# A change to a kernel

A Trainium2 kernel in Tile for eight cores. Each change is traced through the code before it is run; then its result is given, and at the end why.

## The inputs

From the reference program:

~~~python
kernel_name = 'mk_adj_resnorm_d4_adj_128_a78b43'
~~~

The reference program's inputs, by name, type and shape, before any split over the cores:

~~~text
x: bfloat16 [32, 512, 128]
adj: bfloat16 [512, 512]
L0_gnn_q: bfloat16 [128, 128]
L0_gnn_k: bfloat16 [128, 128]
L0_gnn_v: bfloat16 [128, 128]
L1_gnn_Wi: bfloat16 [128, 128]
L1_gnn_bi: bfloat16 [128]
L1_gnn_We: bfloat16 [256, 1]
L1_gnn_be: bfloat16 [1]
L1_gnn_Wn: bfloat16 [256, 128]
L1_gnn_bn: bfloat16 [128]
L1_gnn_Wm: bfloat16 [256, 128]
L1_gnn_bm: bfloat16 [128]
L2_gnn_weight: bfloat16 [3, 1, 128, 128]
L2_gnn_bias: bfloat16 [1, 1, 128]
L3_gnn_w3_w: bfloat16 [128, 256]
L3_gnn_w3_b: bfloat16 [128]
L3_gnn_u3_w: bfloat16 [128, 128]
L3_gnn_u3_b: bfloat16 [128]
L3_gnn_w4_w: bfloat16 [128, 256]
L3_gnn_w4_b: bfloat16 [128]
L3_gnn_w5_w: bfloat16 [128, 256]
L3_gnn_w5_b: bfloat16 [128]
L3_gnn_u5_w: bfloat16 [128, 128]
L3_gnn_u5_b: bfloat16 [128]
~~~

## The kernel

This version passes the check below.

~~~python
import math
from concourse import mybir
from concourse.libnrt import PhysicalAddress, get_dma_mask_from_physical, logical_to_physical_core_id
from concourse.masks import make_identity
ALU = mybir.AluOpType
ACT = mybir.ActivationFunctionType
F32 = mybir.dt.float32
F16 = mybir.dt.float16
BF16 = mybir.dt.bfloat16
NB = 4
P = 128
C = 4
N = 512
EPS = 1e-5
SKEW = 3
def input_shard_spec():
    return {"x": (("core_a", "core_b", "hbm"), None, None)}
def kernel(tc, ins, outs):
    nc = tc.nc
    out = outs[0]
    import contextlib
    with contextlib.ExitStack() as ctx:
        const = ctx.enter_context(tc.sbuf_pool(name="const", bufs=1))
        keep = ctx.enter_context(tc.sbuf_pool(name="keep", bufs=1))
        work = ctx.enter_context(tc.sbuf_pool(name="work", bufs=1))
        psum = ctx.enter_context(tc.psum_pool(name="psum", bufs=1))
        def psB(dtype=F32, b=3):
            return psum.tile([P, 512], dtype, name=f"psB{b}", tag=f"B{b}", bufs=2)
        idb = const.tile([P, P], BF16, name="idb")
        make_identity(nc, idb[:])
        idh = const.tile([P, P], F16, name="idh")
        nc.vector.tensor_copy(idh[:], idb[:])
        ones = const.tile([P, P], F16, name="ones")
        nc.vector.memset(ones[:], 1.0)
        half = const.tile([P, P], F16, name="half")
        nc.vector.memset(half[:], 0.5)
        neghalf = const.tile([P, 4], F32, name="neghalf")
        nc.vector.memset(neghalf[:], -0.5)
        sel = const.tile([P, P], BF16, name="sel")
        nc.gpsimd.memset(sel[:], 0.0)
        nc.gpsimd.memset(sel[0:1], 1.0)
        def load(name, src, shape, eng):
            t = const.tile(shape, BF16, name=name)
            eng.dma_start(out=t[:], in_=src)
            return t
        def load_x(b, eng):
            t = keep.tile([P, C, P], BF16, name=f"xb{b}")
            eng.dma_start(out=t[:], in_=ins["x"][b].rearrange("(p c) d -> p c d", c=C))
            return t
        xb = [None] * NB
        q_s = load("q_s", ins["L0_gnn_q"][:, :], [P, P], nc.sync)
        k_s = load("k_s", ins["L0_gnn_k"][:, :], [P, P], nc.scalar)
        xb[0] = load_x(0, nc.sync)
        xb[1] = load_x(1, nc.scalar)
        v_s = load("v_s", ins["L0_gnn_v"][:, :], [P, P], nc.scalar)
        adjb = load("adjb", ins["adj"][:, :].rearrange("(p c) m -> p c m", c=C), [P, C, N], nc.sync)
        xb[2] = load_x(2, nc.sync)
        xb[3] = load_x(3, nc.sync)
        bias_b = const.tile([P, 8], BF16, name="bias_b")
        cols = ["L1_gnn_bi", "L1_gnn_bn", "L3_gnn_w3_b", "L3_gnn_u3_b", "L3_gnn_w4_b", "L3_gnn_w5_b", "L3_gnn_u5_b"]
        def load_col(i):
            nc.gpsimd.dma_start(out=bias_b[:, i : i + 1], in_=ins[cols[i]][:].unsqueeze(1))
        Wi = load("Wi", ins["L1_gnn_Wi"][:, :], [P, P], nc.sync)
        for i in range(7):
            load_col(i)
        nc.gpsimd.dma_start(out=bias_b[:, 7:8], in_=ins["L1_gnn_be"][:].partition_broadcast(P))
        We = load("We", ins["L1_gnn_We"][:, :].rearrange("(t p) o -> p (t o)", p=P), [P, 2], nc.sync)
        Wn = load("Wn", ins["L1_gnn_Wn"][:, :].rearrange("(t p) o -> p t o", p=P), [P, 2, P], nc.sync)
        Wm = load("Wm", ins["L1_gnn_Wm"][:, :].rearrange("(t p) o -> p t o", p=P), [P, 2, P], nc.sync)
        bm = const.tile([P, P], BF16, name="bm")
        nc.sync.dma_start(out=bm[:], in_=ins["L1_gnn_bm"][:].partition_broadcast(P))
        W2 = load("W2", ins["L2_gnn_weight"][:, :, :, :].rearrange("k a c d -> c (k a) d"), [P, 3, P], nc.sync)
        b2 = const.tile([P, P], BF16, name="b2")
        nc.sync.dma_start(
            out=b2[:], in_=ins["L2_gnn_bias"][:, :, :].rearrange("a b d -> (a b d)").partition_broadcast(P)
        )
        w3 = load("w3", ins["L3_gnn_w3_w"][:, :], [P, 256], nc.sync)
        w4 = load("w4", ins["L3_gnn_w4_w"][:, :], [P, 256], nc.sync)
        w5 = load("w5", ins["L3_gnn_w5_w"][:, :], [P, 256], nc.sync)
        u3 = load("u3", ins["L3_gnn_u3_w"][:, :], [P, P], nc.sync)
        u5 = load("u5", ins["L3_gnn_u5_w"][:, :], [P, P], nc.sync)
        def transpose_to(dst, src, ident, dt):
            ps = psB(dt)
            nc.tensor.transpose(ps[:, 0:P], src, ident)
            nc.vector.tensor_copy(dst, ps[:, 0:P])
        qT = const.tile([P, P], BF16, name="qT")
        kT = const.tile([P, P], BF16, name="kT")
        M = const.tile([P, P], F16, name="M")
        adjT = const.tile([P, C, N], BF16, name="adjT")
        hm = const.tile([P, C, N], F16, name="hm")
        We_rep = const.tile([P, P], BF16, name="We_rep")
        bf = const.tile([P, 8], F32, name="bf")
        be = bf[:, 7:8]
        b1 = const.tile([P, 2], F32, name="b1")
        nb = const.tile([P, 2], F32, name="nb")
        bm1 = const.tile([P, P], F32, name="bm1")
        deg = const.tile([P, C], F32, name="deg")
        dv = const.tile([P, C], F32, name="dv")
        dg = const.tile([P, C, P], F16, name="dg")
        AhT = const.tile([P, C, N], F16, name="AhT")
        WA = const.tile([P, P], F16, name="WA")
        WB = const.tile([P, P], F16, name="WB")
        WC = const.tile([P, P], F16, name="WC")
        tw = const.tile([P, P], F32, name="tw")
        tw2 = const.tile([P, P], F32, name="tw2")
        G3 = const.tile([P, 3, P], F16, name="G3")
        u3T = const.tile([P, P], BF16, name="u3T")
        u5T = const.tile([P, P], BF16, name="u5T")
        b_zr = const.tile([P, 4], F32, name="b_zr")
        def prep_qk():
            transpose_to(qT[:], q_s[:], idb[:], BF16)
            transpose_to(kT[:], k_s[:], idb[:], BF16)
            ps = psB()
            nc.tensor.matmul(ps[:, 0:P], lhsT=qT[:], rhs=kT[:], start=True, stop=True)
            nc.vector.tensor_scalar(M[:], ps[:, 0:P], 1.0 / (8.0 * math.sqrt(128.0)), None, ALU.mult)
        def prep_adj():
            for m in range(C):
                ps = psB(BF16)
                for c in range(C):
                    nc.tensor.transpose(ps[:, c * P : (c + 1) * P], adjb[:, c, m::4], idb[:])
                nc.vector.tensor_copy(adjT[:, m, :], ps[:])
        def prep_rest():
            nc.vector.tensor_copy(bf[:], bias_b[:])
            nc.vector.tensor_scalar(b1[:], bf[:, 0:2], 1.0, None, ALU.add)
            nc.vector.tensor_scalar(nb[:], bf[:, 0:2], -1.0, None, ALU.mult)
            nc.vector.tensor_copy(We_rep[:], We[:, 1:2].to_broadcast([P, P]))
            yield
            nc.vector.tensor_scalar(hm[:], adjT[:], 0.0, 0.005, ALU.is_equal, ALU.mult)
            nc.vector.tensor_add(hm[:], hm[:], adjT[:])
            yield
            ps = psB()
            nc.tensor.matmul(ps[:, 0:P], lhsT=ones[:], rhs=Wm[:, 0], start=True, stop=True)
            nc.vector.tensor_sub(bm1[:], bm[:], ps[:, 0:P])
            yield
            ps = psB()
            for c in range(C):
                for m in range(C):
                    nc.tensor.matmul(
                        ps[:, c : c + 1], lhsT=adjT[:, m, c * P : (c + 1) * P], rhs=ones[:, 0:1],
                        start=m == 0, stop=m == C - 1,
                    )
            nc.vector.tensor_copy(deg[:], ps[:, 0:C])
            nc.gpsimd.tensor_tensor(dv[:], deg[:], neghalf[:], ALU.pow)
            yield
            for c in range(C):
                nc.vector.tensor_scalar(dg[:, c], idh[:], dv[:, c : c + 1], None, ALU.mult)
            for m in range(C):
                ps = psB()
                for c in range(C):
                    nc.tensor.matmul(
                        ps[:, c * P : (c + 1) * P], lhsT=adjb[:, c, m::4], rhs=dg[:, c], start=True, stop=True
                    )
                nc.scalar.activation(AhT[:, m], ps[:], ACT.Copy, scale=dv[:, m : m + 1])
                yield
            nc.gpsimd.tensor_tensor(tw[:], W2[:, 0], W2[:, 1], ALU.add)
            nc.gpsimd.tensor_tensor(WA[:], tw[:], W2[:, 2], ALU.add)
            nc.gpsimd.tensor_scalar(tw2[:], W2[:, 2], -4.0, None, ALU.mult)
            nc.gpsimd.tensor_tensor(WB[:], tw2[:], W2[:, 1], ALU.subtract)
            nc.gpsimd.tensor_scalar(WC[:], W2[:, 2], 2.0, None, ALU.mult)
            yield
            for i, w in enumerate((w3, w4, w5)):
                ps = psB()
                nc.tensor.matmul(ps[:, 0:P], lhsT=w[:, 0:P], rhs=idb[:], start=True, stop=False)
                nc.tensor.matmul(ps[:, 0:P], lhsT=w[:, P : 2 * P], rhs=idb[:], start=False, stop=True)
                nc.vector.tensor_copy(G3[:, i], ps[:, 0:P])
                yield
            transpose_to(u3T[:], u3[:], idb[:], BF16)
            transpose_to(u5T[:], u5[:], idb[:], BF16)
            nc.vector.tensor_add(b_zr[:, 0:1], bf[:, 2:3], bf[:, 3:4])
            nc.vector.tensor_add(b_zr[:, 1:2], bf[:, 4:5], bf[:, 3:4])
            nc.vector.tensor_add(b_zr[:, 2:3], bf[:, 5:6], bf[:, 6:7])
            yield
        def ck(t, c):
            return t[:, c * P : (c + 1) * P]
        def copy_a(dst, src):
            nc.scalar.activation(dst, src, ACT.Copy)
        def layer_norm(b, s, dst):
            st = work.tile([P, C, 3], F32, name=f"st{b}")
            for h in range(2):
                nc.vector.bn_stats(
                    st[:, 2 * h : 2 * h + 2].rearrange("p j k -> p (j k)"),
                    s[:, 2 * h : 2 * h + 2].rearrange("p j d -> p d j"),
                )
            yield
            ve = work.tile([P, C], F32, name=f"ve{b}")
            rs = work.tile([P, C], F32, name=f"rs{b}")
            nm = work.tile([P, 1], F32, name=f"nm{b}")
            nc.gpsimd.tensor_scalar(ve[:], st[:, :, 2], 1.0 / P, EPS, ALU.mult, ALU.add)
            nc.gpsimd.tensor_tensor(rs[:], ve[:], neghalf[:], ALU.pow)
            nc.gpsimd.tensor_scalar(nm[:], st[:, 3, 1:2], rs[:, 3:4], -1.0, ALU.mult, ALU.mult)
            yield
            nc.scalar.activation(dst[:, 3], s[:, 3], ACT.Identity, bias=nm[:], scale=rs[:, 3:4])
            for c in (2, 0, 1):
                eng = nc.gpsimd if c == 2 else nc.vector
                eng.tensor_scalar(dst[:, c], s[:, c], st[:, c, 1:2], rs[:, c : c + 1], ALU.subtract, ALU.mult)
            yield
        def to_feature(b, dst, src, ident=None, dt=F16):
            ps = psB(dt, b)
            for c in range(C):
                nc.tensor.transpose(ck(ps, c), src[:, c], (ident or idh)[:])
            nc.vector.tensor_copy(dst[:], ps[:])
        def elu_plus_1(b, dst, ps, neg_bias, bias_plus_1):
            u = work.tile([P, N], F16, name=f"elu_u{b}", tag=f"d{b}")
            nc.scalar.activation(u[:], ps[:], ACT.Relu, bias=neg_bias, scale=-1.0)
            e = work.tile([P, N], F16, name=f"elu_e{b}", tag=f"b{b}")
            nc.scalar.activation(e[:], u[:], ACT.Exp, scale=-1.0)
            nc.vector.scalar_tensor_tensor(dst[:], ps[:], bias_plus_1, e[:], ALU.add, ALU.max)
        def weighted(b, pairs, src):
            halves = []
            for h in range(2):
                ps = psB(F32, b).rearrange("p (c f) -> p c f", c=2)
                for j in range(2):
                    for m in range(C):
                        nc.tensor.matmul(
                            ps[:, j, 0:129], lhsT=ck(pairs[:, m], 2 * h + j), rhs=src[:, m], start=m == 0, stop=m == C - 1
                        )
                halves.append(ps)
            return halves
        fin = keep.tile([P, NB, C, P], BF16, name="fin")
        def batch(b):
            xT = work.tile([P, N], BF16, name=f"xT{b}", tag=f"a{b}")
            to_feature(b, xT, xb[b], idb, BF16)
            if b == 0:
                prep_qk()
            yield
            YT = work.tile([P, N], F16, name=f"YT{b}", tag=f"b{b}")
            ps = psB(F32, b)
            nc.tensor.matmul(ps[:], lhsT=M[:], rhs=xT[:], start=True, stop=True)
            copy_a(YT[:], ps[:])
            yield
            th = work.tile([P, C, N], F16, name=f"th{b}", tag=f"T{b}")
            if b == 0:
                prep_adj()
            E = work.tile([P, C, N], F16, name=f"E{b}")
            for m in range(C):
                ps = psB(F32, b)
                nc.tensor.matmul(ps[:], lhsT=ck(xT, m), rhs=YT[:], start=True, stop=True)
                nc.scalar.activation(th[:, m], ps[:], ACT.Tanh)
                if m % 2:
                    nc.scalar.activation(E[:, m - 1 : m + 1], th[:, m - 1 : m + 1], ACT.Exp, scale=8.0)
                    nc.vector.tensor_mul(E[:, m - 1 : m + 1], E[:, m - 1 : m + 1], adjT[:, m - 1 : m + 1])
                    yield
            xv = work.tile([P, C, 129], F16, name=f"xv{b}", tag=f"p{b}")
            nc.gpsimd.memset(xv[:, :, 128:129], 1.0)
            ps = psB(F32, b)
            for c in range(C):
                nc.tensor.matmul(ck(ps, c), lhsT=ck(xT, c), rhs=v_s[:], start=True, stop=True)
            copy_a(xv[:, :, 0:P], ps[:].rearrange("p (c d) -> p c d", c=C))
            yield
            halves = weighted(b, E, xv)
            rec = work.tile([P, C], F32, name=f"rec{b}")
            s = work.tile([P, C, P], F32, name=f"s{b}")
            for h, ps in enumerate(halves):
                nc.vector.reciprocal(rec[:, 2 * h : 2 * h + 2], ps[:, :, 128])
                for j in range(2):
                    c = 2 * h + j
                    nc.vector.scalar_tensor_tensor(
                        s[:, c], ps[:, j, 0:P], rec[:, c : c + 1], xb[b][:, c], ALU.mult, ALU.add
                    )
            yield
            x1 = work.tile([P, C, P], F16, name=f"x1_{b}")
            yield from layer_norm(b, s, x1)
            x1T = work.tile([P, N], F16, name=f"x1T{b}", tag=f"a{b}")
            to_feature(b, x1T, x1)
            x1b = work.tile([P, C, P], F32, name=f"x1b{b}")
            nc.gpsimd.tensor_tensor(x1b[:], x1[:], bm1[:].unsqueeze(1).to_broadcast([P, C, P]), ALU.add)
            yield
            xhT = work.tile([P, N], F16, name=f"xhT{b}", tag=f"c{b}")
            ps = psB(F32, b)
            nc.tensor.matmul(ps[:], lhsT=Wi[:], rhs=x1T[:], start=True, stop=True)
            elu_plus_1(b, xhT, ps, nb[:, 0:1], b1[:, 0:1])
            nc.vector.tensor_scalar(xhT[:], xhT[:], -1.0, None, ALU.add)
            yield
            ps = psB(F32, b)
            for c in range(C):
                nc.tensor.matmul(ps[:, c : c + 1], lhsT=ck(xhT, c), rhs=We[:, 0:1], start=True, stop=True)
            asb = work.tile([P, C], F32, name=f"asb{b}")
            nc.vector.tensor_scalar(asb[:], ps[:, 0:C], be, 0.5, ALU.add, ALU.mult)
            pt = psB(F32, b)
            nc.tensor.matmul(pt[:], lhsT=We_rep[:], rhs=xhT[:], start=True, stop=True)
            e = work.tile([P, C, N], F16, name=f"e{b}", tag=f"T{b}")
            for c in range(C):
                nc.scalar.activation(e[:, c], pt[:], ACT.Tanh, bias=asb[:, c : c + 1], scale=0.5)
            yield
            P1 = work.tile([P, C, P], F16, name=f"P1{b}", tag=f"p{b}")
            ps = psB(F32, b)
            for c in range(C):
                nc.tensor.matmul(ck(ps, c), lhsT=ck(xhT, c), rhs=Wn[:, 0], start=True, stop=True)
            nc.scalar.activation(P1[:], ps[:].rearrange("p (c d) -> p c d", c=C), ACT.Copy, scale=0.5)
            yield
            pr = psB(F32, b)
            pa = psB(F32, b)
            for h in range(2):
                eh = e[:, 2 * h : 2 * h + 2]
                nc.vector.tensor_scalar(eh, eh, 1.0, None, ALU.add)
                nc.vector.tensor_mul(eh, eh, hm[:, 2 * h : 2 * h + 2])
                for m in (2 * h, 2 * h + 1):
                    nc.tensor.matmul(pr[:], lhsT=half[:], rhs=e[:, m], start=m == 0, stop=m == C - 1)
                    nc.tensor.matmul(pa[:], lhsT=P1[:, m], rhs=e[:, m], start=m == 0, stop=False)
                yield
            xs = work.tile([P, N], F16, name=f"xs{b}", tag=f"d{b}")
            nc.vector.tensor_mul(xs[:], pr[:], xhT[:])
            nc.tensor.matmul(pa[:], lhsT=Wn[:, 1], rhs=xs[:], start=False, stop=True)
            yield
            rT = work.tile([P, N], F16, name=f"rT{b}", tag=f"a{b}")
            elu_plus_1(b, rT, pa, nb[:, 1:2], b1[:, 1:2])
            yield
            ps = psB(F32, b)
            for c in range(C):
                nc.tensor.matmul(ck(ps, c), lhsT=ck(rT, c), rhs=Wm[:, 0], start=True, stop=False)
                nc.tensor.matmul(ck(ps, c), lhsT=ck(xhT, c), rhs=Wm[:, 1], start=False, stop=True)
            s = work.tile([P, C, P], F32, name=f"s{b}")
            nc.vector.tensor_add(s[:], ps[:].rearrange("p (c d) -> p c d", c=C), x1b[:])
            yield
            x2 = work.tile([P, C, P], F16, name=f"x2_{b}")
            yield from layer_norm(b, s, x2)
            x2T = work.tile([P, N], F16, name=f"x2T{b}", tag=f"c{b}")
            to_feature(b, x2T, x2)
            yield
            U = work.tile([P, C, P], F16, name=f"U{b}", tag=f"b{b}")
            ps = psB(F32, b)
            for c in range(C):
                nc.tensor.matmul(ck(ps, c), lhsT=ck(x2T, c), rhs=WC[:], start=True, stop=True)
            copy_a(U[:], ps[:].rearrange("p (c d) -> p c d", c=C))
            yield
            def propagate(src, W, biased):
                ps = psB(F32, b)
                for c in range(C):
                    if biased:
                        nc.tensor.matmul(ck(ps, c), lhsT=sel[:], rhs=b2[:], start=True, stop=False)
                    nc.tensor.matmul(
                        ck(ps, c), lhsT=ck(x2T, c), rhs=W[:], start=not biased, stop=False
                    )
                    for m in range(C):
                        nc.tensor.matmul(
                            ck(ps, c), lhsT=ck(AhT[:, m], c), rhs=src[:, m], start=False, stop=m == C - 1,
                        )
                return ps[:].rearrange("p (c d) -> p c d", c=C)
            V = work.tile([P, C, P], F16, name=f"V{b}", tag=f"d{b}")
            copy_a(V[:], propagate(U, WB, False))
            yield
            s = work.tile([P, C, P], F32, name=f"s{b}")
            nc.vector.scalar_tensor_tensor(s[:], propagate(V, WA, True), 0.0, x2[:], ALU.max, ALU.add)
            yield
            x3 = work.tile([P, C, P], F16, name=f"x3_{b}")
            yield from layer_norm(b, s, x3)
            hT = work.tile([P, N], F16, name=f"hT{b}")
            to_feature(b, hT, x3)
            yield
            htok = x3
            for step in range(5):
                ps = psB(F32, b)
                for m in range(C):
                    nc.tensor.matmul(ps[:], lhsT=htok[:, m], rhs=adjT[:, m], start=m == 0, stop=m == C - 1)
                mT = work.tile([P, N], F16, name=f"mT{b}", tag=f"a{b}")
                copy_a(mT[:], ps[:])
                yield
                g = []
                for i in (1, 0):
                    ps = psB(F32, b)
                    nc.tensor.matmul(ps[:], lhsT=u3T[:], rhs=hT[:], start=True, stop=False)
                    nc.tensor.matmul(ps[:], lhsT=G3[:, i], rhs=mT[:], start=False, stop=True)
                    t = work.tile([P, N], F16, name=f"g{i}{b}", tag=f"{'cb'[i]}{b}")
                    nc.scalar.activation(t[:], ps[:], ACT.Sigmoid, bias=b_zr[:, i : i + 1])
                    g.append(t)
                r, z = g
                yield
                rh = work.tile([P, N], F16, name=f"rh{b}", tag=f"d{b}")
                nc.vector.tensor_mul(rh[:], r[:], hT[:])
                ps = psB(F32, b)
                nc.tensor.matmul(ps[:], lhsT=G3[:, 2], rhs=mT[:], start=True, stop=False)
                nc.tensor.matmul(ps[:], lhsT=u5T[:], rhs=rh[:], start=False, stop=True)
                yield
                hv = work.tile([P, N], F16, name=f"hv{b}")
                nc.scalar.activation(hv[:], ps[:], ACT.Tanh, bias=b_zr[:, 2:3])
                nc.vector.tensor_sub(hv[:], hv[:], hT[:])
                nc.vector.tensor_mul(hv[:], hv[:], z[:])
                nc.vector.tensor_add(hT[:], hT[:], hv[:])
                yield
                ps = psB(F16, b)
                for c in range(C):
                    nc.tensor.transpose(ck(ps, c), ck(hT, c), idh[:])
                p3 = ps[:].rearrange("p (c d) -> p c d", c=C)
                if step < 4:
                    htok = work.tile([P, C, P], F16, name=f"htok{b}")
                    nc.vector.tensor_copy(htok[:], p3)
                    yield
            s = work.tile([P, C, P], F32, name=f"s{b}")
            nc.vector.tensor_add(s[:], p3, x3[:])
            yield from layer_norm(b, s, fin[:, b])
        every = keep.tile([P, 8, NB, C * P], BF16, name="every")
        with tc.collective(replica_groups=[list(range(8))], shared_outs=[every[:]], sems=NB) as cc:
            def gather(b):
                outv = out[:, :, :].rearrange("(r b) (p c) d -> b p r (c d)", b=NB, c=C)[b]
                finv = fin[:, b].rearrange("p c d -> p (c d)")
                for arm in tc.SwitchCoreId([mybir.EngineType.Pool, mybir.EngineType.SP], n=256):
                    rank = arm.logical % 8
                    chip = arm.logical - rank
                    dst = logical_to_physical_core_id(chip, arm.node_id_4)
                    if rank:
                        pa = PhysicalAddress.from_phys(dst, node_id=arm.node_id_4)
                        cc.remote_dma(
                            every[:, rank, b], finv, remote_sem=cc.sems[b], pid=pa.pnc, routing_id=pa.rid,
                            dma_engine_mask=get_dma_mask_from_physical(int(arm) % 128, dst),
                        )
                    else:
                        nc.sync.dma_start(out=outv[:, 0], in_=finv)
                        if b == first_gather:
                            cc.wait_entry_barrier(synchronizes=[every[:]])
                        total = 0
                        for r in range(1, 8):
                            src = logical_to_physical_core_id(chip + r, arm.node_id_4)
                            total += get_dma_mask_from_physical(src, dst).bit_count()
                        cc.wait_inc(cc.sems[b], total, acquire=[every[:, 1:8, b]])
                        nc.sync.dma_start(out=outv[:, 1:8], in_=every[:, 1:8, b])
            first_gather = 0
            live = [batch(b) for b in range(NB)]
            prep = prep_rest()
            age = [0] * NB
            rnd = 0
            while any(live):
                for b in range(NB):
                    if live[b] is None or rnd < b * SKEW:
                        continue
                    try:
                        next(live[b])
                    except StopIteration:
                        live[b] = None
                        gather(b)
                if rnd >= 4:
                    next(prep, None)
                rnd += 1
~~~

## The check

Each version is built for the chip and then run in the instruction-level simulator with its race detector on. The run must end, and the outputs must be finite and agree with the reference within bounds. A version can fail by a data race, a semaphore race, a deadlock, NaN or inf, wrong values, a read of memory that it has not written, or a refusal by the build. The simulator fills memory that was never written with NaN and refuses most reads of bytes that still belong to an earlier tile. Tile gives a tile its slot at its first write; tiles of one tag take their slots in the order in which the code first writes them, while other ready work may be reordered; a deadlock over slots is found when the kernel is built. The race detector takes semaphore waits and drains, with what follows from them, as order. Queue order serves between TensorE's matmuls and transposes, except in the row-tile case below; on another engine it does not order a compute instruction's write after an earlier compute instruction's read, whatever the distance. It also counts as data races, when nothing orders them, two engines on one PSUM bank and 32-partition quadrant, reads included; two matmuls from different row tiles of one tiling mode into one bank and quadrant; and two Pool instructions in which different Q7 cores both read or both write the same 16 partitions, the cores being counted from each operand's start partition. A wait on an engine's compute instruction covers its earlier compute instructions. Most reads of SBUF or PSUM bytes last written under another tensor's name are refused, padding included.

## Change 1, to the kernel above

~~~diff
--- before.py
+++ after.py
@@ -245,7 +245,7 @@
             ps = psB(F32, b)
             for c in range(C):
                 nc.tensor.matmul(ck(ps, c), lhsT=ck(xT, c), rhs=v_s[:], start=True, stop=True)
-            copy_a(xv[:, :, 0:P], ps[:].rearrange("p (c d) -> p c d", c=C))
+            nc.gpsimd.tensor_copy(xv[:, :, 0:P], ps[:].rearrange("p (c d) -> p c d", c=C))
             yield
             halves = weighted(b, E, xv)
             rec = work.tile([P, C], F32, name=f"rec{b}")
@@ -286,7 +286,7 @@
             ps = psB(F32, b)
             for c in range(C):
                 nc.tensor.matmul(ck(ps, c), lhsT=ck(xhT, c), rhs=Wn[:, 0], start=True, stop=True)
-            nc.scalar.activation(P1[:], ps[:].rearrange("p (c d) -> p c d", c=C), ACT.Copy, scale=0.5)
+            nc.gpsimd.tensor_scalar(P1[:], ps[:].rearrange("p (c d) -> p c d", c=C), 0.5, None, ALU.mult)
             yield
             pr = psB(F32, b)
             pa = psB(F32, b)
~~~

### Trace

1. The diff has two hunks, both inside `batch(b)`.
   - Hunk 1: the evacuation of the `v_s` matmuls, from `copy_a(xv[:, :, 0:P], ps[:]...)` on ScalarE to `nc.gpsimd.tensor_copy(...)`. Destination `xv{b}`, tag `p{b}`, F16 [128, 4, 129], columns 0..127 of each c. Source `ps`, tag `B{b}`, one 2 KiB PSUM bank.
   - Hunk 2: the evacuation of the `Wn[:, 0]` matmuls, from `nc.scalar.activation(P1[:], ..., ACT.Copy, scale=0.5)` to `nc.gpsimd.tensor_scalar(P1[:], ..., 0.5, None, ALU.mult)`. Destination `P1{b}`, tag `p{b}`, F16 [128, 4, 128]. Source again a `B{b}` PSUM bank.
   - No semaphore, tag, shape or index is altered.

2. Hunk 1, the source's memory. `ps = psB(F32, b)` resolves to `psum.tile([P, 512], dtype, ..., tag=f"B{b}", bufs=2)`, and `psum = ctx.enter_context(tc.psum_pool(name="psum", bufs=1))`. So `ps` is a PSUM tile: 512 × 4 = 2048 bytes per partition, one bank. The four tags with two slots fill all 8 banks. The rearranged view `"p (c d) -> p c d"` only splits the free dimension and remains in PSUM. Is there an SBUF copy in between? The preceding lines are `nc.tensor.matmul(ck(ps, c), lhsT=ck(xT, c), rhs=v_s[:], start=True, stop=True)` and then the new line. TensorE writes only PSUM, and nothing moves the data to SBUF first.

3. Hunk 1, the engine. The call is `nc.gpsimd.tensor_copy`, an explicit engine, not `nc.any`, so no engine picking can route it elsewhere. The Trainium skill's page on PSUM says GpSimd can neither read nor write PSUM, and that a GpSimd operation with a PSUM operand fails the compiler back end's verifier. The input here is such an operand. The suspicion that this instruction is illegal is therefore followed to a failure, met for b = 0 first and for b = 1, 2, 3 in the same way.

4. Does the rest of hunk 1 hold? For b = 0: `nc.gpsimd.memset(xv[:, :, 128:129], 1.0)` writes column 128 of each c, while the copy writes columns 0..127; the two ranges are disjoint, so all 129 columns read by `rhs=src[:, m]` in `weighted` have a writer under the name `xv0`. Shapes match at [128, 4, 128] on both sides. F32 to F16 was already the conversion in the old line. Tile derives the wait from the matmuls to the copy and from the copy to the `weighted` matmuls by tile accesses. The only fault in the hunk is the operand's memory.

5. Hunk 2, the source. `ps = psB(F32, b)` again is a PSUM tile, written by `nc.tensor.matmul(ck(ps, c), lhsT=ck(xhT, c), rhs=Wn[:, 0], start=True, stop=True)` for c = 0..3, columns 0..127, 128..255, 256..383 and 384..511. The new line reads it with `nc.gpsimd.tensor_scalar`. This has the same illegal PSUM input. The arithmetic alone would agree: `0.5, None, ALU.mult` gives the same scale as `scale=0.5`.

6. Is there an existing Pool access to PSUM that would show the builder accepting one? The other Pool operations read: `deg`, `neghalf` (SBUF, and `deg` is first copied out by `nc.vector.tensor_copy(deg[:], ps[:, 0:C])`); `W2`, `tw`, `tw2`; `st`, `ve`, `rs`; `s[:, c]` with c = 2, where `s` is a `work` tile; `x1` and `bm1`. All are `const` or `work` tiles in SBUF. In `prep_adj` and `to_feature` the evacuations are by VectorE. No printed line puts a PSUM operand on Pool, so nothing offers an exception.

7. Could a different fault come earlier? Slots: `xv` and `P1` keep tag `p{b}`, first written in the same order by `memset` and then by the `P1` write, and `weighted` reads `xv` before `P1` is written, so no new slot cycle appears. Pool's added instructions work on partition 0 onward on both sides, the cores each on their own 16, so the Pool core rule does not bite. A run-time fault such as a PSUM bank conflict needs an instruction that was admitted; this one is rejected on its operands before any simulation.

8. Weighing: two sites carry a PSUM input on GpSimd, in all four batches, independent of schedule. Hunk 1's copy in batch 0 is met first when the code is traced; hunk 2's is the same fault. Data flow, shapes and slots are otherwise sound. The forecast is that the build refuses the kernel because a Pool instruction reads PSUM.

Verdict before the run: the build refuses it (chance of passing: 2 in 100).

### Result

The version was refused by the build.

~~~text
ValueError: I-275 (InstTensorCopy): ins[0], tensor 'psB0_270', is in PSUM, which the Pool engine (nc.gpsimd) cannot read or write, and the compiler refuses it. Issue this instruction on nc.vector or nc.scalar, or give it a tensor in SBUF
~~~

## Trying a fix

Step 3 found this fault: I-275 (InstTensorCopy) is hunk 1's Pool copy in batch 0, and its ins[0], psB0_270, is the PSUM tile. Step 5 names the second site. Both evacuations need an engine that reads PSUM; VectorE still keeps them off ScalarE.

~~~diff
--- before.py
+++ after.py
@@ -246,5 +246,5 @@
             for c in range(C):
                 nc.tensor.matmul(ck(ps, c), lhsT=ck(xT, c), rhs=v_s[:], start=True, stop=True)
-            nc.gpsimd.tensor_copy(xv[:, :, 0:P], ps[:].rearrange("p (c d) -> p c d", c=C))
+            nc.vector.tensor_copy(xv[:, :, 0:P], ps[:].rearrange("p (c d) -> p c d", c=C))
             yield
             halves = weighted(b, E, xv)
@@ -287,5 +287,5 @@
             for c in range(C):
                 nc.tensor.matmul(ck(ps, c), lhsT=ck(xhT, c), rhs=Wn[:, 0], start=True, stop=True)
-            nc.gpsimd.tensor_scalar(P1[:], ps[:].rearrange("p (c d) -> p c d", c=C), 0.5, None, ALU.mult)
+            nc.vector.tensor_scalar(P1[:], ps[:].rearrange("p (c d) -> p c d", c=C), 0.5, None, ALU.mult)
             yield
             pr = psB(F32, b)
~~~

VectorE may read the one PSUM input of each line and write F16 to SBUF, so the refusal goes. No tile, tag or byte of space is added, and the order of first writes stays. Pool's memset of column 128 and VectorE's columns 0 to 127 are disjoint. The scale 0.5 is kept. The remaining risk is a changed schedule that exposes a hidden race, which is small because Tile derives the waits. Chance of passing: 95 in 100.

The patched version passed the check.

The run confirms that, with both evacuations on VectorE, the build accepts the kernel and the check passes; the patched version was not run on a chip. The patch cures the fault and adds no order beyond the data's own. It gives up the move to Pool, while ScalarE stays relieved of both reads. Neither hunk was tested alone. The printed Pool lines show no further PSUM operand to mend.

## Why change 1 failed

The deciding rule is that Pool has no read or write access to PSUM. The message states it, and the Trainium skill's PSUM page agrees. Before the change, `copy_a` and `nc.scalar.activation` protected these lines, because ScalarE may read PSUM. The refused build gives no program.

The trace in hindsight. The forecast was right, by the right cause. Step 3 decided it, resting on step 2's trace of `ps` to the PSUM pool.

One slip is in step 6, "The other Pool operations read: ... All are `const` or `work` tiles in SBUF": `load_col` and the load of `L1_gnn_be` are Pool DMAs that read DRAM inputs, and `cc.remote_dma` reads `fin`, a `keep` tile. None reads PSUM, so its conclusion stands.

Step 5's site was never refused in a run of its own; the patched version has neither Pool read. It keeps the order of first writes on tag `p{b}` that step 7 describes and passes. Step 7's claim about the Pool cores stays untested, since the changed Pool instructions never ran.

To carry over. When an instruction is moved to `nc.gpsimd`, trace every operand, read or written, to the pool that allocated it: a PSUM tile is refused there, however well shape, dtype and arithmetic agree.
